# A change to a kernel

A Trainium2 kernel in raw Bass. Each change is traced through the code before it is run; then its result is given, and at the end why.

## The inputs

The reference program's inputs, by name, type and shape:

~~~text
x: float32 [8, 256, 512]
ctx_512: float32 [8, 256, 128]
L0_ffn_w_gate: float32 [2048, 512]
L0_ffn_w_up: float32 [2048, 512]
L0_ffn_w_down: float32 [512, 2048]
~~~

## The kernel

This version passes the check below. Parts that the changes do not touch are left out, as marked.

~~~python
from contextlib import ExitStack
import numpy as np
import concourse.bass as bass
from concourse import mybir
F32, BF16, F8, U32 = mybir.dt.float32, mybir.dt.bfloat16, mybir.dt.float8e4, mybir.dt.uint32
ALU, ACT, AX = mybir.AluOpType, mybir.ActivationFunctionType, mybir.AxisListType
P = 128
B, S, E = 8, 256, 512
NC = S // P
CTX = 128
D = 16
H, KV = E // D, CTX // D
G = H // KV
HH = H // 2
I = 2048
EC, IC = E // P, I // P
IB = 512
NB = I // IB
Q_TERMS, K_TERMS = (0, 0, 0, 1, 1, 2), (0, 1, 2, 0, 1, 0)
KROWS = D * len(Q_TERMS)
MROWS = KROWS + 3
QW = E + CTX
Q_GROUPS = ((0, 2), (2, 4), (4, 5))
BLK = 32
EPS = 1e-5
EXPONENT = 0x7F800000
MAG = 2.0 ** 22
LAG_STATS = -16
STATS_AHEAD, SOONER = 2, 4
LAG_LN = -15
LAG_QT = -14
LAG_LOW = -3
LAG_HIGH = 2
LAG_NEG = 4
LAG_M = 4
LAG_EXP = 6
LAG_PV = LAG_EXP + 1
LAG_OT = (LAG_EXP + 5, LAG_EXP + 9)
LAG_LN2 = LAG_EXP + 10
LAG_HT = LAG_LN2 + 2
LAG_FFN = LAG_LN2 + 3
LAG_DOWN = LAG_FFN + 2
STEPS = B * KV
DELAYS = (6, 5)
FIRST = LAG_STATS + DELAYS[0]
LAST = STEPS + LAG_DOWN + 2
LONE = STEPS + LAG_EXP
NORM = {"y": 0, "max": 0, "y8": 1, "yq": 1, "h": 2}
LATE_NORM = ({"y": LONE + 2, "max": LONE + 2, "y8": LONE + 2, "yq": LONE + 3, "h": LONE + 4},
             {"y": LONE + 4, "max": LONE + 5, "y8": LONE + 5, "yq": LONE + 6, "h": LONE + 7})
W_STEPS = range(FIRST, FIRST + 24)
LATE = 2
DOWN_SCALE = -32.0
def build(nc, x, ctx, w_gate, w_up, w_down, out):
    stack = ExitStack()
    with stack:
        def sb(name, shape, dt):
            return stack.enter_context(nc.sbuf_tensor(name, shape, dt))
        def ps(name, shape, dt=F32):
            return stack.enter_context(nc.psum_tensor(name, shape, dt))
        def sem(name):
            return stack.enter_context(nc.semaphore(name))
        wT = sb("wT", [P, 3, EC * I], BF16)
        xr = sb("xr", [P, B, NC, E], F32)
        qT = [sb(f"qT{i}", [MROWS, H, S], BF16) for i in range(2)]
        kT = [sb(f"kT{i}", [MROWS, KV, S], BF16) for i in range(3)]
        pt = [sb(f"pt{i}", [P, NC, G * S], F32) for i in range(2)]
        oT = sb("oT", [P, KV, S], F32)
        va = sb("va", [P, 4, NC, KV, 32], F32)
        qc = sb("qc", [P, NC, QW], F32)
        qTs = sb("qTs", [P, 3, QW // P, S], BF16)
        ident = sb("ident", [P, P], BF16)
        identf = sb("identf", [P, P], F32)
        minus = sb("minus", [P, P], BF16)
        neghalf = sb("neghalf", [P, NC], F32)
        stats = sb("stats", [P, NC, 6], F32)
        meanvar = sb("meanvar", [P, NC, 2], F32)
        veps = sb("veps", [P, NC], F32)
        rstd = sb("rstd", [P, NC], F32)
        shift = sb("shift", [P, NC], F32)
        nm = sb("nm", [P, 2, NC, H], F32)
        nres = sb("nres", [P, NC, HH], F32)
        ns = sb("ns", [P, NC, 3, HH], BF16)
        mT = sb("mT", [3 * HH, S], BF16)
        rden = sb("rden", [P, 16], F32)
        att = sb("att", [P, 2, 16, D], F32)
        res = sb("res", [P, E], F32)
        stats2 = sb("stats2", [P, NC, 6], F32)
        meanvar2 = sb("meanvar2", [P, NC, 2], F32)
        veps2 = sb("veps2", [P, NC], F32)
        rstd2 = sb("rstd2", [P, NC], F32)
        shift2 = sb("shift2", [P, NC], F32)
        ffn = sb("ffn", [P, 6144], F32)
        NBK = E // BLK
        y_max, y_exp, y_inv = (sb(n, [P, NBK], F32) for n in ("y_max", "y_exp", "y_inv"))
        u_max, u_inv = (sb(n, [P, IB // BLK], F32) for n in ("u_max", "u_inv"))
        u_exp = [sb(f"u_exp{i}", [P, IB // BLK], F32) for i in range(2)]
        def part(first, words, dt):
            v = ffn[:, first:first + words]
            return v if dt == F32 else v.bitcast(dt)
        y = part(4608, E, F32)
        th = part(512, IB, F32)
        gth = part(1536, IB, F32)
        u = [part(first, IB, F32) for first in (2048, 0)]
        u8, u8c, y8, y8c = (part(first, 128, F8) for first in (2816, 2944, 5120, 5248))
        uq, yq = (part(first, 256, BF16) for first in (3328, 5376))
        hT = part(5632, 512, BF16).rearrange("p (t c i) -> p t c i", t=2, c=EC)
        uT = part(4096, 512, BF16).rearrange("p (t c i) -> p t c i", t=2, c=IB // P)
        CH = 1024
        NCHUNK = 3 * I * E // (P * CH)
        WPER = NCHUNK // 3
        WB = CH // BLK
        wy = [part(CH * i, CH, F32) for i in range(2)]
        wsum = part(2 * CH, CH, F32)
        wq = [part(3 * CH + CH // 2 * i, CH // 2, BF16) for i in range(3)]
        late_x = xr[:, B - LATE:B].rearrange("p b c e -> p (b c e)")
        wnat = [late_x[:, CH * i:CH * i + CH] for i in range(2)] + [sb("wspare", [P, CH], F32)[:, :]]
        winv = [sb(f"winv{i}", [P, WB], F32) for i in range(2)]
        wexp = [sb(f"wexp{i}", [P, WB], F32) for i in range(3)]
        wmax = sb("wmax", [P, WB], F32)
        scores_ps = [ps(f"scores{i}", [P, 2 * S]) for i in range(3)]
        gate_ps = ps("gate_ps", [P, IB])
        up_ps = ps("up_ps", [P, IB])
        abank = ps("abank", [P, 512])
        wabs = ps("wabs", [P, CH])
        down_ps, obank = wabs[:, 0:E], wabs[:, 512:768]
        abank_bf = abank[:, :].bitcast(BF16)
        fbank_bf, hbank_bf = wabs[:, 768:1024].bitcast(BF16), obank.bitcast(BF16)
        wbank = [gate_ps[:, :].bitcast(BF16), up_ps[:, :].bitcast(BF16)]
        q_scratch = nc.dram_tensor("q_scratch", [B, 3, QW, S], BF16).ap()
        x_loaded = [sem(f"x_loaded{b}") for b in range(B)]
        ctx_loaded = sem("ctx_loaded")
        id_zero = sem("id_zero")
        id_one = sem("id_one")
        idf_one = sem("idf_one")
        va_zero = sem("va_zero")
        va_one = sem("va_one")
        k_ones = sem("k_ones")
        half_set = sem("half_set")
        w_max = sem("w_max")
        w_exp = sem("w_exp")
        w_inv = sem("w_inv")
        w_norm = sem("w_norm")
        w_abs = sem("w_abs")
        w_sum = sem("w_sum")
        w_rounded = sem("w_rounded")
        w_clipped = sem("w_clipped")
        w_scaledback = sem("w_scaledback")
        w_transposed = sem("w_transposed")
        w_placed = sem("w_placed")
        ln_stats = sem("ln_stats")
        ln_aggr = sem("ln_aggr")
        ln_veps = sem("ln_veps")
        ln_rstd = sem("ln_rstd")
        ln_shift = sem("ln_shift")
        ln_done = sem("ln_done")
        q_one = sem("q_one")
        q_less_one = sem("q_less_one")
        q_two = sem("q_two")
        q_less_two = sem("q_less_two")
        minus_one = sem("minus_one")
        va_set = sem("va_set")
        q_transposed = sem("q_transposed")
        q_stored = sem("q_stored")
        qT_low = sem("qT_low")
        qT_high = sem("qT_high")
        smax_ready = sem("smax_ready")
        max_done = sem("max_done")
        n_one = sem("n_one")
        n_res = sem("n_res")
        n_two = sem("n_two")
        n_three = sem("n_three")
        m_transposed = sem("m_transposed")
        m_loaded = sem("m_loaded")
        sexp_ready = sem("sexp_ready")
        exp_done = sem("exp_done")
        pv_done = sem("pv_done")
        o_transposed = sem("o_transposed")
        den_done = sem("den_done")
        x1_done = sem("x1_done")
        l2_stats = sem("l2_stats")
        l2_aggr = sem("l2_aggr")
        l2_veps = sem("l2_veps")
        l2_rstd = sem("l2_rstd")
# ... lines 185 to 215 left out
        def chunk_source(n):
            w, k = weights[n // WPER], n % WPER
            if n < 2 * WPER:
                return w[k * 256:(k + 1) * 256, :].rearrange("(r p) h -> p r h", p=P)
            return w[k // 2 * P:k // 2 * P + P, k % 2 * CH:k % 2 * CH + CH].rearrange("p (r h) -> p r h", r=2)
        def stage(s, lag):
            k = s - lag
            return k if 0 <= k < STEPS else None
        def batch(s, lag):
            k = s - lag
            return k // KV if 0 <= k < STEPS and k % KV == 0 else None
        def early(s, lag):
            for b, delay in enumerate(DELAYS):
                if s == lag + KV * b + delay:
                    return b
            b = batch(s, lag)
            return None if b is None or b < len(DELAYS) else b
        def first_stats(s):
            b = early(s + STATS_AHEAD, LAG_STATS)
            if b is not None and b >= SOONER:
                return b
            b = early(s, LAG_STATS)
            return b if b is not None and b < SOONER else None
        def half_batch(s, lag):
            k = s - lag
            return k // 4 if 0 <= k < STEPS and k % 4 == 0 else None
        def q_group(s):
            for b in range(B):
                for group in range(3):
                    if b < len(DELAYS) and s == LAG_QT + KV * b + DELAYS[b] + group:
                        return 3 * b + group
                    if b >= len(DELAYS) and s == LAG_QT + KV * b + (0, 3, 4)[group]:
                        return 3 * b + group
            return None
        def tile(s, lag):
            k = s - lag
            return k // NB if 0 <= k < STEPS and k % NB == 0 else None
        def norm(s, phase):
            for c in range(NC):
                if s == LATE_NORM[c][phase]:
                    return NC * (B - 1) + c
            t = tile(s, LAG_LN2 + NORM[phase])
            return None if t is None or t >= NC * (B - 1) else t
        def second_stats(s):
            if s == LONE + 1:
                return B - 1
            b = batch(s, LAG_LN2)
            return None if b == B - 1 else b
        def chunk(s, lag):
            return W_STEPS.index(s - lag) if s - lag in W_STEPS else None
        def extra_uses(s):
# ... lines 267 to 282 left out
            return [None, None]
        def in_q(s):
            uses, g = extra_uses(s), stage(s, LAG_PV)
            return g is not None and uses[0] is not None and uses[0][0] == "q" and pv_early(g)
        def values_last(s):
            return in_q(s) or stage(s, 0) is None
        def pv_early(g):
            return g + LAG_PV <= W_STEPS[-1] + 2
# ... lines 291 to 307 left out
        EARLY = sum(use[0] == "pv" for use in a_order)
# ... lines 309 to 312 left out
        def _(sp):
            sp.dma_start(xr[:, 0], x[0].rearrange("(c p) e -> p c e", p=P)).then_inc(x_loaded[0], 16)
            sp.dma_start(qc[:, :, E:QW], ctx[0].rearrange("(c p) e -> p c e", p=P)).then_inc(ctx_loaded, 16)
            for s in range(FIRST, LAST):
                b = early(s, LAG_STATS + 1)
                if b is not None and b + 1 < B:
                    if b + 1 == B - LATE:
                        sp.wait_ge(w_norm, NCHUNK)
                        sp.wait_ge(w_max, NCHUNK)
                    sp.dma_start(xr[:, b + 1], x[b + 1].rearrange("(c p) e -> p c e", p=P)).then_inc(x_loaded[b + 1], 16)
                i = q_group(s - 1)
# ... lines 324 to 380 left out
            def blocks(t):
                return t.rearrange("p (n o) -> p n o", o=BLK)
            def spread(t):
                n = t.shape[-1]
                return t.rearrange("p (n o) -> p n o", o=1).broadcast_to([P, n, BLK])
            def scale_u(s):
                v = stage(s, LAG_FFN + 1)
                if v is not None:
                    pool.wait_ge(u_inved, v + 1)
                    pool.wait_ge(u8c_done, v)
                    gp.tensor_tensor(blocks(u8), blocks(u[v % 2]), spread(u_inv[:, :]), ALU.mult, saturate=False).then_inc(u8_done, 1)
            def scale_y(s):
                t = norm(s, "y8")
                if t is not None:
                    pool.wait_ge(y_inved, t + 1)
                    pool.wait_ge(y8c_done, t)
                    gp.tensor_tensor(blocks(y8), blocks(y), spread(y_inv[:, :]), ALU.mult, saturate=False).then_inc(y8_done, 1)
            def second_scale(s):
                b = second_stats(s)
                if b is not None:
                    pool.wait_ge(l2_aggr, NC * (b + 1))
                    gp.tensor_scalar(veps2[:, :], meanvar2[:, :, 1], EPS, None, ALU.add).then_inc(l2_veps, 1)
                    pool.wait_ge(l2_veps, b + 1)
                    pool.wait_ge(l2_done, NC * b)
                    gp.tensor_tensor(rstd2[:, :], veps2[:, :], neghalf[:, :], ALU.pow).then_inc(l2_rstd, 1)
                    pool.wait_ge(l2_rstd, b + 1)
                    for c in range(NC):
                        gp.tensor_scalar(shift2[:, c:c + 1], meanvar2[:, c, 0:1], -1.0, rstd2[:, c:c + 1], ALU.mult, ALU.mult).then_inc(l2_shift, 1)
            def restore_u(s):
                v = stage(s, LAG_FFN + 1)
                if v is not None:
                    pool.wait_ge(u8c_done, v + 1)
                    pool.wait_ge(u_transposed, v)
                    gp.tensor_tensor(blocks(uq), blocks(u8c), spread(u_exp[v % 2][:, :]), ALU.mult).then_inc(uq_done, 1)
            def restore_y(s):
                t = norm(s, "yq")
                if t is not None:
                    pool.wait_ge(y8c_done, t + 1)
                    pool.wait_ge(h_transposed, t)
                    gp.tensor_tensor(blocks(yq), blocks(y8c), spread(y_exp[:, :]), ALU.mult).then_inc(yq_done, 1)
            def add_down(v):
                if v is not None and v % NB == NB - 1 and v < STEPS - 1:
                    pool.wait_ge(down_copied, v // NB + 1)
                    xt = xr[:, v // NB // NC, v // NB % NC]
                    gp.tensor_tensor(xt, xt, res[:, :], ALU.add).then_inc(out_done, 1)
            def add_heads(use):
                if use and use[0] == "o":
                    i = use[1]
                    b, half, c = i // 4, i // 2 % 2, i % 2
                    pool.wait_ge(abank_read, a_read["o", i])
                    xh = xr[:, b, c, half * 256:half * 256 + 256]
                    gp.tensor_tensor(xh, xh, att[:, c].rearrange("p h d -> p (h d)"), ALU.add).then_inc(x1_done, 1)
# ... lines 433 to 459 left out
                restore_u(s)
                restore_y(s)
                add_down(stage(s, LAG_DOWN + 1))
                b = first_stats(s)
                if b is not None:
                    pool.wait_ge(ln_aggr, 2 * (b + 1))
                    gp.tensor_scalar(veps[:, :], meanvar[:, :, 1], EPS, None, ALU.add).then_inc(ln_veps, 1)
                    pool.wait_ge(ln_veps, b + 1)
                    pool.wait_ge(ln_done, 2 * b)
                    gp.tensor_tensor(rstd[:, :], veps[:, :], neghalf[:, :], ALU.pow).then_inc(ln_rstd, 1)
                    pool.wait_ge(ln_rstd, b + 1)
                    for c in range(NC):
                        gp.tensor_scalar(shift[:, c:c + 1], meanvar[:, c, 0:1], -1.0, rstd[:, c:c + 1], ALU.mult, ALU.mult).then_inc(ln_shift, 1)
                for use in extra_uses(s):
                    add_heads(use)
            for s in range(LONE, LAST):
                uses = extra_uses(s)
                scale_u(s)
                add_heads(uses[0])
                restore_u(s)
                add_heads(uses[1])
                restore_y(s)
                scale_y(s)
                second_scale(s)
                if s > LONE:
                    add_down(stage(s, LAG_DOWN + 2))
        @block.scalar
        def _(act):
            sc = nc.scalar
            wg = wT[:, :, :].rearrange("p w (c i) -> p w c i", c=EC)
            wd = wT[:, 2, :].rearrange("p (c o) -> p c o", c=IC)
            def load_weights(n):
                act.dma_start(wnat[n % 3].rearrange("p (r h) -> p r h", r=2), chunk_source(n)).then_inc(w_loaded[n % 3], 16)
            def exps(s, n):
                g = stage(s, LAG_EXP)
                if g is None:
                    return
                if n == 0 and g >= 2:
                    act.wait_ge(pv_done, g - 1)
                tc, hp = n // 2, n % 2
                act.wait_ge(sexp_ready, 4 * g + n + 1)
                sc.activation(pt[g % 2][:, tc, hp * 512:hp * 512 + 512], s_bank["exp", 4 * g + n][:, :], ACT.Exp,
                              scale=float(D) ** -0.5).then_inc(exp_done, 1)
            def q_term(use, term):
                if not use or use[0] != "q":
                    return
                b, (first, last) = use[1] // 3, Q_GROUPS[use[1] % 3]
                if term == 0 and first == 0:
                    act.wait_ge(q_stored, 16 * b)
                act.wait_ge((q_transposed, q_less_one, q_less_two)[term], use[1] + 1)
                sc.activation(qTs[:, term, first:last, :].rearrange("p q s -> p (q s)"), abank[:, 0:(last - first) * S],
                              ACT.Copy).then_inc((q_one, q_two, abank_read)[term], 1)
                if term == 2 and last == QW // P and b + 1 < B:
                    act.wait_ge(q_transposed, 3 * (b + 1))
                    act.wait_ge(va_set, NC * (b + 1))
                    act.dma_start(qc[:, :, E:QW], ctx[b + 1].rearrange("(c p) e -> p c e", p=P)).then_inc(ctx_loaded, 16)
            def attended(s):
                g = stage(s, LAG_PV)
                if g is not None:
                    act.wait_ge(pv_done, g + 1)
                    if g >= KV:
                        act.wait_ge(o_transposed, 4 * (g // KV - 1) + 2 * (g % KV // 4) + 2)
                    if pv_early(g):
                        sc.activation(oT[:, g % KV, :], abank[:, 0:S], ACT.Copy).then_inc(abank_read, 1)
                    else:
                        sc.activation(oT[:, g % KV, :], obank, ACT.Copy).then_inc(o_copied, 1)
            def extra(use):
                if use and use[0] == "m":
                    act.wait_ge(m_transposed, use[1] + 1)
                    act.wait_ge(m_loaded, 48 * use[1])
                    sc.activation(mT[:, :], abank_bf[0:3 * HH, 0:S], ACT.Copy).then_inc(abank_read, 1)
            def copy_down(s):
                v = stage(s, LAG_DOWN + 1)
                if v is not None and v % NB == NB - 1 and v < STEPS - 1:
                    act.wait_ge(down_done, v + 1)
                    act.wait_ge(out_done, v // NB)
                    sc.activation(res[:, :], down_ps, ACT.Copy, scale=DOWN_SCALE).then_inc(down_copied, 1)
            def tanh_gate(s):
                v = stage(s, LAG_FFN)
                if v is not None:
                    act.wait_ge(gate_ready, v + 1)
                    act.wait_ge(gth_done, v)
                    sc.activation(th, gate_ps[:, :], ACT.Tanh, scale=-2.0).then_inc(th_done, 1)
            def silu_gate(s):
                v = stage(s, LAG_FFN)
                if v is not None:
                    act.wait_ge(gate_ready, v + 1)
                    act.wait_ge(gth_done, v)
                    act.wait_ge(u_done, v - 1)
                    sc.activation((gth, th)[v % 2], gate_ps[:, :], ACT.Silu, scale=-4.0).then_inc(gth_done, 1)
            def copy_u(s):
                v = stage(s, LAG_DOWN)
                if v is not None:
                    act.wait_ge(u_transposed, v + 1)
                    if norm(s, "h") is not None:
                        act.wait_ge(h_transposed, norm(s, "h") + 1)
                    if v >= 2:
                        act.wait_ge(down_done, v - 1)
                    sc.activation(uT[:, v % 2].rearrange("p c i -> p (c i)"), fbank_bf[:, 0:IB], ACT.Copy).then_inc(fbank_read, 1)
            def copy_h(s):
                t = norm(s, "h")
                if t is not None:
                    act.wait_ge(h_transposed, t + 1)
                    if t >= 2:
                        act.wait_ge(up_ready, NB * (t - 1))
                    sc.activation(hT[:, t % 2].rearrange("p c i -> p (c i)"), hbank_bf[:, 0:E], ACT.Copy).then_inc(fbank_read, 1)
            def normalise(s):
                t = norm(s, "y")
                if t is not None:
                    act.wait_ge(l2_shift, t + 1)
                    act.wait_ge(y8_done, t)
                    sc.activation(y, xr[:, t // NC, t % NC], ACT.Identity, bias=shift2[:, t % NC:t % NC + 1],
                                  scale=rstd2[:, t % NC:t % NC + 1]).then_inc(l2_done, 1)
            for n in range(3):
                load_weights(n)
            act.wait_ge(id_one, 1)
            for i in range(3):
                sc.activation(kT[i][KROWS:MROWS, :, :].rearrange("p h s -> p (h s)"),
                              ident[KROWS:MROWS, 0:1].broadcast_to([MROWS - KROWS, KV * S]),
                              ACT.Copy, scale=0.0, bias=1.0).then_inc(k_ones, 1)
            for s in range(FIRST, LONE):
                uses = extra_uses(s)
                n = chunk(s, 1)
                if n is not None:
                    act.wait_ge(w_norm, n + 1)
                    if n >= 1:
                        act.wait_ge(w_rounded, n)
                    sc.activation(wabs[:, :], wy[n % 2], ACT.Abs, scale=MAG).then_inc(w_abs, 1)
                    if n + 3 < NCHUNK:
                        act.wait_ge(w_max, n + 1)
                        load_weights(n + 3)
                exps(s, 0)
                copy_down(s)
                tanh_gate(s)
                extra(uses[0])
                q_term(uses[0], 0)
                exps(s, 1)
                copy_u(s)
                copy_h(s)
                q_term(uses[0], 1)
                exps(s, 2)
                if in_q(s):
                    q_term(uses[0], 2)
                if not values_last(s):
                    attended(s)
                n = chunk(s, 4)
                if n is not None:
                    w, k = n // WPER, n % WPER
                    act.wait_ge(w_transposed, n + 1)
                    if w < 2:
                        sc.activation(wg[:, w, :, k * 256:k * 256 + 256].rearrange("p c (r i) -> p r c i", r=2),
                                      wbank[n % 2].rearrange("p (r c i) -> p r c i", r=2, c=EC), ACT.Copy).then_inc(w_placed, 1)
                    else:
                        sc.activation(wd[:, k % 2 * 8:k % 2 * 8 + 8, k // 2 * P:k // 2 * P + P],
                                      wbank[n % 2].rearrange("p (c i) -> p c i", c=8), ACT.Copy).then_inc(w_placed, 1)
                exps(s, 3)
                m_copy = half_batch(s, LAG_M) is not None and uses[0] is None
                if m_copy:
                    extra(uses[1])
                if values_last(s) and not in_q(s):
                    attended(s)
                normalise(s)
                if in_q(s):
                    attended(s)
                else:
                    q_term(uses[0], 2)
                if not m_copy:
                    extra(uses[1])
                b = early(s, LAG_LN)
                if b is not None:
                    act.wait_ge(ln_shift, 2 * (b + 1))
                    act.wait_ge(q_transposed, 3 * b)
                    for c in range(NC):
                        sc.activation(qc[:, c, 0:E], xr[:, b, c], ACT.Identity, bias=shift[:, c:c + 1],
                                      scale=rstd[:, c:c + 1]).then_inc(ln_done, 1)
                    act.wait_ge(ctx_loaded, 16 * (b + 1))
                    act.wait_ge(va_one, 1)
                    if b >= 4:
                        act.wait_ge(pv_done, KV * (b - 3))
                    for c in range(NC):
                        sc.activation(va[:, b % 4, c, :, 0:D], qc[:, c, E:QW].rearrange("p (h d) -> p h d", d=D),
                                      ACT.Copy).then_inc(va_set, 1)
            for s in range(LONE, LAST):
                attended(s)
                silu_gate(s)
                copy_h(s)
                copy_u(s)
                copy_down(s)
                normalise(s)
        @block.vector
        def _(dve):
            ve = nc.vector
            def block_max(out_, in_):
                return ve.tensor_reduce(out_, in_.rearrange("p (n o) -> p n o", o=BLK), AX.X, ALU.max,
                                        apply_absolute_value=True)
            def exponent(out_, in_):
                return ve.tensor_scalar(out_.bitcast(U32), in_.bitcast(U32), EXPONENT, None, ALU.bitwise_and)
            def inverse(out_, in_, power):
                return ve.tensor_scalar(out_.bitcast(U32), in_.bitcast(U32), -1.0, float((254 - power) << 23),
                                        ALU.mult, ALU.add)
            def row_max(s, n):
                g = stage(s, 0)
                if g is None:
                    return
                b, hp, c = g // KV, n // 2, n % 2
                if n == 0 and g % 4 == 0 and b >= 2:
                    dve.wait_ge(n_res, 2 * (b - 2) + g % KV // 4 + 1)
                dve.wait_ge(smax_ready, 4 * g + n + 1)
                h = G * (g % KV) + 2 * hp
                scores = s_bank["max", 4 * g + n][:, :].rearrange("p (h s) -> p h s", h=2)
                ve.tensor_reduce(nm[:, b % 2, c, h:h + 2], scores, AX.X, ALU.max, negate=True).then_inc(max_done, 1)
            def normalise_heads(use):
                if not use or use[0] != "o":
                    return
                i = use[1]
                ot = abank[:, :].rearrange("p (h d) -> p h d", d=32)
                dve.wait_ge(o_transposed, i + 1)
                ve.reciprocal(rden[:, :], ot[:, :, D]).then_inc(den_done, 1)
                dve.wait_ge(den_done, i + 1)
                if i >= 2:
                    dve.wait_ge(x1_done, i - 1)
                ve.tensor_tensor(att[:, i % 2], ot[:, :, 0:D],
                                 rden[:, :].rearrange("p (h o) -> p h o", o=1).broadcast_to([P, 16, D]),
                                 ALU.mult).then_inc(abank_read, 1)
            def weights_max(s):
                n = chunk(s, 0)
                if n is not None:
                    dve.wait_ge(w_loaded[n % 3], 16 * (n // 3 + 1))
                    block_max(wmax[:, :], wnat[n % 3]).then_inc(w_max, 1)
            def weights_exponent(s):
                n = chunk(s, 0)
                if n is not None:
                    dve.wait_ge(w_max, n + 1)
                    if n >= 3:
                        dve.wait_ge(w_scaledback, n - 2)
                    exponent(wexp[n % 3][:, :], wmax[:, :]).then_inc(w_exp, 1)
            def weights_inverse(s):
                n = chunk(s, 0)
                if n is not None:
                    dve.wait_ge(w_exp, n + 1)
                    if n >= 2:
                        dve.wait_ge(w_norm, n - 1)
                    inverse(winv[n % 2][:, :], wexp[n % 3][:, :], -2).then_inc(w_inv, 1)
            def weights_add(s):
                n = chunk(s, 1)
                if n is not None:
                    dve.wait_ge(w_abs, n + 1)
                    if n >= 1:
                        dve.wait_ge(w_rounded, n)
                    ve.scalar_tensor_tensor(wsum, wabs[:, :], 1.5 * MAG, wy[n % 2], ALU.max, ALU.add).then_inc(w_sum, 1)
            def weights_round(s):
                n = chunk(s, 1)
                if n is not None:
                    dve.wait_ge(w_sum, n + 1)
                    if n >= 3:
                        dve.wait_ge(w_transposed, n - 2)
                    ve.scalar_tensor_tensor(wq[n % 3], wabs[:, :], 1.5 * MAG, wsum, ALU.max, ALU.subtract).then_inc(w_rounded, 1)
            def weights_clip(s):
                n = chunk(s, 2)
                if n is not None:
                    dve.wait_ge(w_rounded, n + 1)
                    ve.tensor_scalar(wq[n % 3], wq[n % 3], 6.0, -6.0, ALU.min, ALU.max).then_inc(w_clipped, 1)
            def clip_u(s):
                v = stage(s, LAG_FFN + 1)
                if v is not None:
                    dve.wait_ge(u8_done, v + 1)
                    dve.wait_ge(uq_done, v)
                    ve.tensor_scalar(u8c, u8, 7.5 / 64, -7.5 / 64, ALU.min, ALU.max, saturate=False).then_inc(u8c_done, 1)
            late_max, late_exp = scores_ps[0][:, 0:IB // BLK], scores_ps[0][:, IB // BLK:2 * IB // BLK]
            def max_u(s):
                vb = stage(s, LAG_FFN + 1)
                if vb is not None:
                    dve.wait_ge(u_done, vb + 1)
                    block_max(late_max if s >= LONE else u_max[:, :], u[vb % 2]).then_inc(u_maxed, 1)
            def exponent_u(s):
                vb = stage(s, LAG_FFN + 1)
                if vb is not None:
                    dve.wait_ge(u_maxed, vb + 1)
                    if vb >= 2:
                        dve.wait_ge(uq_done, vb - 1)
                    exponent(u_exp[vb % 2][:, :], u_max[:, :]).then_inc(u_exped, 1)
            def scales_u(s):
                vb = stage(s, LAG_FFN + 1)
                if vb is not None:
                    dve.wait_ge(u_maxed, vb + 1)
                    exponent(late_exp, late_max).then_inc(u_exped, 1)
                    dve.wait_ge(u_exped, vb + 1)
                    dve.wait_ge(u8_done, vb)
                    inverse(u_inv[:, :], late_exp, 4).then_inc(u_inved, 1)
                    dve.wait_ge(uq_done, vb - 1)
                    exponent(u_exp[vb % 2][:, :], late_max).then_inc(u_kept, 1)
            def inverse_u(s):
                vb = stage(s, LAG_FFN + 1)
                if vb is not None:
                    dve.wait_ge(u_exped, vb + 1)
                    dve.wait_ge(u8_done, vb)
                    inverse(u_inv[:, :], u_exp[vb % 2][:, :], 4).then_inc(u_inved, 1)
            def second_stats_rows(s):
                bs = second_stats(s)
                if bs is not None:
                    dve.wait_ge(x1_done, 4 * bs + 4)
                    dve.wait_ge(l2_aggr, NC * bs)
                    for c in range(NC):
                        ve.bn_stats(stats2[:, c], xr[:, bs, c]).then_inc(l2_stats, 1)
            def second_aggregate(s):
                bs = second_stats(s)
                if bs is not None:
                    dve.wait_ge(l2_veps, bs)
                    dve.wait_ge(l2_shift, NC * bs)
                    for c in range(NC):
                        dve.wait_ge(l2_stats, NC * bs + c + 1)
                        ve.bn_aggr(meanvar2[:, c], stats2[:, c]).then_inc(l2_aggr, 1)
            def multiply_gate(s):
                vg = stage(s, LAG_FFN)
                if vg is not None:
                    dve.wait_ge(th_done, vg + 1)
                    dve.wait_ge(u_done, vg)
                    ve.scalar_tensor_tensor(gth, th, 1.0, gate_ps[:, :], ALU.add, ALU.mult).then_inc(gth_done, 1)
            def multiply_up(s):
                vg = stage(s, LAG_FFN)
                if vg is not None:
                    dve.wait_ge(up_ready, vg + 1)
                    dve.wait_ge(gth_done, vg + 1)
                    if vg >= 2:
                        dve.wait_ge(u8_done, vg - 1)
                        dve.wait_ge(u_maxed, vg - 1)
                    ve.tensor_tensor(u[vg % 2], gth, up_ps[:, :], ALU.mult).then_inc(u_done, 1)
            def multiply_silu(s):
                vg = stage(s, LAG_FFN)
                if vg is not None:
                    dve.wait_ge(up_ready, vg + 1)
                    dve.wait_ge(gth_done, vg + 1)
                    dve.wait_ge(u8_done, vg - 1)
                    dve.wait_ge(u_maxed, vg - 1)
                    ve.scalar_tensor_tensor(u[vg % 2], (gth, th)[vg % 2], -0.5, up_ps[:, :], ALU.mult, ALU.mult).then_inc(u_done, 1)
            def clip_y(s):
                t1 = norm(s, "yq")
                if t1 is not None:
                    dve.wait_ge(y8_done, t1 + 1)
                    dve.wait_ge(yq_done, t1)
                    ve.tensor_scalar(y8c, y8, 7.5 / 64, -7.5 / 64, ALU.min, ALU.max, saturate=False).then_inc(y8c_done, 1)
# ... lines 801 to 845 left out
                    for c in range(NC):
                        dve.wait_ge(ln_stats, 2 * b + c + 1)
                        dve.wait_ge(ln_veps, b)
                        dve.wait_ge(ln_done, 2 * b)
                        ve.bn_aggr(meanvar[:, c], stats[:, c]).then_inc(ln_aggr, 1)
                if t is not None:
                    dve.wait_ge(y_exped, t + 1)
                    inverse(y_inv[:, :], y_exp[:, :], 4).then_inc(y_inved, 1)
            dve.wait_ge(exp_done, 4 * STEPS)
            for s in range(LONE, LAST):
                uses = extra_uses(s)
                v = stage(s, LAG_DOWN + 1)
                if v == STEPS - 1:
                    dve.wait_ge(down_done, v + 1)
                    ve.scalar_tensor_tensor(xr[:, v // NB // NC, v // NB % NC], down_ps, DOWN_SCALE,
                                            xr[:, v // NB // NC, v // NB % NC], ALU.mult, ALU.add).then_inc(out_done, 1)
                max_u(s)
                normalise_heads(uses[0])
                scales_u(s)
                clip_y(s)
                multiply_silu(s)
                normalise_heads(uses[1])
                clip_u(s)
                second_stats_rows(s)
                second_aggregate(s)
                t = norm(s, "max")
                if t is not None:
                    dve.wait_ge(l2_done, t + 1)
                    block_max(y_max[:, :], y).then_inc(y_maxed, 1)
                    dve.wait_ge(y_maxed, t + 1)
                    dve.wait_ge(yq_done, t)
                    exponent(y_exp[:, :], y_max[:, :]).then_inc(y_exped, 1)
                    dve.wait_ge(y_exped, t + 1)
                    inverse(y_inv[:, :], y_exp[:, :], 4).then_inc(y_inved, 1)
        @block.tensor
        def _(pe):
            te = nc.tensor
            pe.wait_ge(id_one, 1)
            pe.wait_ge(idf_one, 1)
            def max_scores(s, n):
                g = stage(s, 0)
                if g is None:
                    return
                b, kv, hp, c = g // KV, g % KV, n // 2, n % 2
                if n == 0 and kv == 0:
                    pe.wait_ge(qT_low, 192 * (b + 1))
                if n == 0 and kv == 4:
                    pe.wait_ge(qT_high, 96 * (b + 1))
                kind, before = s_before["max", 4 * g + n] or (None, 0)
                if kind == "max":
                    pe.wait_ge(max_done, before + 1)
                if kind == "exp":
                    pe.wait_ge(exp_done, before + 1)
                for j in range(2):
                    last = te.matmul(s_bank["max", 4 * g + n][:, j * S:j * S + S], qT[b % 2][0:KROWS, G * kv + 2 * hp + j, c * P:c * P + P],
                                     kT[b % 3][0:KROWS, kv, :], start=True, stop=True)
                last.then_inc(smax_ready, 1)
            def exp_scores(s, n):
                g = stage(s, LAG_EXP)
                if g is None:
                    return
                b, kv, tc, hp = g // KV, g % KV, n // 2, n % 2
                if n == 0 and g == 0:
                    pe.wait_ge(k_ones, 3)
                if n == 0 and kv % 4 == 0:
                    pe.wait_ge(m_loaded, 48 * (g // 4 + 1))
                kind, before = s_before["exp", 4 * g + n] or (None, 0)
                if kind == "max":
                    pe.wait_ge(max_done, before + 1)
                if kind == "exp":
                    pe.wait_ge(exp_done, before + 1)
                h = G * kv + 2 * hp
                te.matmul(s_bank["exp", 4 * g + n][:, :], kT[b % 3][0:MROWS, kv, tc * P:tc * P + P],
                          qT[b % 2][0:MROWS, h:h + 2, :].rearrange("p h s -> p (h s)"), start=True, stop=True).then_inc(sexp_ready, 1)
            def extra(use):
                if not use:
                    return
                kind, i = use
                if kind == "q":
                    b, (first, end) = i // 3, Q_GROUPS[i % 3]
                    pe.wait_ge(ln_done, 2 * (b + 1))
                    pe.wait_ge(ctx_loaded, 16 * (b + 1))
                    pe.wait_ge(abank_read, a_read[use] - 1)
                    for q in range(first, end):
                        for c in range(NC):
                            at = (q - first) * S + c * P
                            last = te.matmul(abank[:, at:at + P], qc[:, c, q * P:q * P + P], identf[:, :], is_transpose=True,
                                             start=(at == 0), stop=(q == end - 1 and c == NC - 1))
                    last.then_inc(q_transposed, 1)
                if kind == "m":
                    pe.wait_ge(n_three, i + 1)
                    pe.wait_ge(abank_read, a_read[use] - 1)
                    for c in range(NC):
                        last = te.transpose(abank_bf[0:3 * HH, c * P:c * P + P], ns[:, c].rearrange("p t h -> p (t h)"), ident[:, :])
                    last.then_inc(m_transposed, 1)
                if kind == "o":
                    b, half, c = i // 4, i // 2 % 2, i % 2
                    pe.wait_ge(abank_read, a_read[use] - 1)
                    g = KV * b + 4 * half + 3
                    if not pv_early(g):
                        pe.wait_ge(o_copied, g + 1 - EARLY)
                    for j in range(4):
                        last = te.transpose(abank[:, j * P:j * P + P], oT[:, 4 * half + j, c * P:c * P + P], identf[:, :])
                    last.then_inc(o_transposed, 1)
            def q_less(use, term):
                if not use or use[0] != "q":
                    return
                first, end = Q_GROUPS[use[1] % 3]
                pe.wait_ge(minus_one, 1)
                pe.wait_ge((q_one, q_two)[term], use[1] + 1)
                te.matmul(abank[:, 0:(end - first) * S], minus[:, :], qTs[:, term, first:end, :].rearrange("p q s -> p (q s)"),
                          start=False, stop=True, skip_group_check=True).then_inc((q_less_one, q_less_two)[term], 1)
            def values(s):
                g = stage(s, LAG_PV)
                if g is not None:
                    pe.wait_ge(exp_done, 4 * g + 4)
                    pe.wait_ge(va_set, NC * (g // KV + 1))
                    if pv_early(g):
                        pe.wait_ge(abank_read, a_read["pv", g] - 1)
                    else:
                        pe.wait_ge(fbank_read, f_before(s + 1 if s < LONE else s))
                    if g == EARLY:
                        pe.wait_ge(w_rounded, NCHUNK)
                    if g > EARLY:
                        pe.wait_ge(o_copied, g - EARLY)
                    home = abank[:, 0:S] if pv_early(g) else obank
                    for tc in range(NC):
                        for j in range(G):
                            last = te.matmul(home[32 * j:32 * j + 32, :], va[:, g // KV % 4, tc, g % KV, :],
                                             pt[g % 2][:, tc, j * S:j * S + S], start=(tc == 0), stop=(tc == NC - 1))
                    last.then_inc(pv_done, 1)
            def f_before(s):
                return sum(stage(r, LAG_DOWN) is not None for r in range(FIRST, s)) + sum(norm(r, "h") is not None for r in range(FIRST, s))
            def late_values(s):
                return max(0, (STEPS if s >= LONE else s - LAG_PV) - EARLY)
            def gate(s):
                vf = stage(s, LAG_FFN)
                if vf is not None:
                    t, col = vf // NB, vf % NB * IB
                    if vf == 0:
                        pe.wait_ge(w_placed, NCHUNK)
                    pe.wait_ge(fbank_read, f_read["h", t])
                    pe.wait_ge(gth_done, vf)
                    for c in range(EC):
                        last = te.matmul(gate_ps[:, :], hT[:, t % 2, c, :], wT[:, 0, c * I + col:c * I + col + IB],
                                         start=(c == 0), stop=(c == EC - 1))
                    last.then_inc(gate_ready, 1)
            def u_transposes(s):
                vd = stage(s, LAG_DOWN)
                if vd is not None:
                    pe.wait_ge(uq_done, vd + 1)
                    pe.wait_ge(fbank_read, f_before(s))
                    pe.wait_ge(o_copied, late_values(s))
                    for j in range(IB // P):
                        last = te.transpose(fbank_bf[:, j * P:(j + 1) * P], uq[:, j * P:(j + 1) * P], ident[:, :])
                    last.then_inc(u_transposed, 1)
            def h_transposes(s):
                tn = norm(s, "h")
                if tn is not None:
                    pe.wait_ge(yq_done, tn + 1)
                    pe.wait_ge(fbank_read, f_before(s))
                    pe.wait_ge(o_copied, late_values(s))
                    if tn == 0:
                        pe.wait_ge(w_rounded, NCHUNK)
                    for j in range(EC):
                        last = te.transpose(hbank_bf[:, j * P:j * P + P], yq[:, j * P:j * P + P], ident[:, :])
                    last.then_inc(h_transposed, 1)
            def up(s):
                vf = stage(s, LAG_FFN)
                if vf is not None:
                    pe.wait_ge(u_done, vf)
                    t, col = vf // NB, vf % NB * IB
                    for c in range(EC):
                        last = te.matmul(up_ps[:, :], hT[:, t % 2, c, :], wT[:, 1, c * I + col:c * I + col + IB],
                                         start=(c == 0), stop=(c == EC - 1))
                    last.then_inc(up_ready, 1)
            def down(s):
                v = stage(s, LAG_DOWN)
                if v is not None:
                    blk = v % NB
                    pe.wait_ge(fbank_read, f_read["u", v])
                    if blk == 0:
                        pe.wait_ge(down_copied, v // NB)
                    for j in range(IB // P):
                        c = blk * (IB // P) + j
                        last = te.matmul(down_ps, uT[:, v % 2, j, :], wT[:, 2, c * E:c * E + E],
                                         start=(c == 0), stop=(c == IC - 1))
                    last.then_inc(down_done, 1)
            for s in range(FIRST, LONE):
                uses = extra_uses(s)
                exp_scores(s, 0)
                max_scores(s, 0)
                gate(s)
                extra(uses[0])
                exp_scores(s, 1)
                max_scores(s, 1)
                u_transposes(s)
                if stage(s, 0) is not None:
                    h_transposes(s)
                up(s)
                if stage(s, 0) is None:
                    h_transposes(s)
                q_less(uses[0], 0)
                exp_scores(s, 2)
                max_scores(s, 2)
                if in_q(s):
                    q_less(uses[0], 1)
                if not values_last(s):
                    values(s)
                exp_scores(s, 3)
                max_scores(s, 3)
                if not in_q(s):
                    q_less(uses[0], 1)
                m_first = half_batch(s, LAG_M) is not None and uses[0] is None
                if m_first:
                    extra(uses[1])
                if values_last(s) and not in_q(s):
                    values(s)
                down(s)
                if in_q(s):
                    values(s)
                if not m_first:
                    extra(uses[1])
                n = chunk(s, 3)
                if n is not None:
                    pe.wait_ge(w_scaledback, n + 1)
                    if n >= 2:
                        pe.wait_ge(w_placed, n - 1)
                    for j in range(CH // P):
                        last = te.transpose(wbank[n % 2][:, j * P:(j + 1) * P], wq[n % 3][:, j * P:j * P + P], ident[:, :])
                    last.then_inc(w_transposed, 1)
            for s in range(LONE, LAST):
                uses = extra_uses(s)
                values(s)
                gate(s)
                extra(uses[0])
                if s == LONE:
                    u_transposes(s)
                    h_transposes(s)
                up(s)
                extra(uses[1])
                if s > LONE:
                    if stage(s, LAG_DOWN) is not None:
                        down(s - 1)
                    u_transposes(s)
                    h_transposes(s)
                if stage(s, LAG_DOWN) == STEPS - 1:
                    down(s)
_INS = ["x", "ctx_512", "L0_ffn_w_gate", "L0_ffn_w_up", "L0_ffn_w_down"]
def kernel(**inputs):
    import concourse.bacc as bacc
    from concourse.bass_utils import run_bass_kernel_spmd
    nc = bacc.Bacc("TRN2", target_bir_lowering=False, num_devices=1)
    arrays, args = {}, []
    for name in _INS:
        a = np.ascontiguousarray(inputs[name])
        arrays[f"in_{name}"] = a
        args.append(nc.dram_tensor(f"in_{name}", a.shape, mybir.dt.from_np(a.dtype), kind="ExternalInput").ap())
    args.append(nc.dram_tensor("out_0", (B, S, E), F32, kind="ExternalOutput").ap())
    build(nc, *args)
    r = run_bass_kernel_spmd(nc, [arrays], core_ids=[0])
    return r.results[0]["out_0"]
~~~

## The check

Each version is built for the chip and then run in the instruction-level simulator with its race detector on. The run must end, and the outputs must be finite and agree with the reference within bounds. A version can fail by a data race, a semaphore race, a deadlock, NaN or inf, wrong values, a read of memory that it has not written, or a refusal by the build. The simulator fills memory that was never written with NaN and refuses most reads of bytes that still belong to an earlier tile.

## Change 1, to the kernel above

~~~diff
--- before.py
+++ after.py
@@ -41,7 +41,7 @@
 LAG_FFN = LAG_LN2 + 3
 LAG_DOWN = LAG_FFN + 2
 STEPS = B * KV
-DELAYS = (6, 5)
+DELAYS = (8, 7)
 FIRST = LAG_STATS + DELAYS[0]
 LAST = STEPS + LAG_DOWN + 2
 LONE = STEPS + LAG_EXP
@@ -983,7 +983,7 @@
                 if vf is not None:
                     t, col = vf // NB, vf % NB * IB
                     if vf == 0:
-                        pe.wait_ge(w_placed, NCHUNK)
+                        pe.wait_ge(w_placed, NCHUNK - 1)
                     pe.wait_ge(fbank_read, f_read["h", t])
                     pe.wait_ge(gth_done, vf)
                     for c in range(EC):
@@ -1014,6 +1014,8 @@
                 vf = stage(s, LAG_FFN)
                 if vf is not None:
                     pe.wait_ge(u_done, vf)
+                    if vf == 0:
+                        pe.wait_ge(w_placed, NCHUNK)
                     t, col = vf // NB, vf % NB * IB
                     for c in range(EC):
                         last = te.matmul(up_ps[:, :], hT[:, t % 2, c, :], wT[:, 1, c * I + col:c * I + col + IB],
~~~

### Trace

1. The hunks.
 - Hunk 1: `DELAYS` (6, 5) → (8, 7). It moves `FIRST`, `W_STEPS`, `early`, and `q_group` for batches 0 and 1. Touched, among others: `qc`, `qTs`, `abank`, the weight buffers, `wbank`, and the `q_*`, `ln_*` and `w_*` semaphores.
 - Hunk 2: for vf = 0 `gate` waits for `w_placed` ≥ `NCHUNK - 1`; it writes `gate_ps`.
 - Hunk 3: for vf = 0 `up` gains a wait for `w_placed` ≥ `NCHUNK`; it writes `up_ps`.

2. Constants: KV = 8, STEPS = 64, NCHUNK = 3·2048·512/(128·1024) = 24, LAG_EXP = 6, LAG_LN2 = 16, LAG_FFN = 19. `FIRST` goes from -10 to -8, and `W_STEPS` from -10..13 to -8..15. `NORM["h"]` gives the first h transposes at s = 18, and vf = 0 falls at s = 19.

3. Weight pipeline. Chunk 0: maximum at s = -8, transposes at -5, placing at -4. A middle chunk, 12: 4, 7, 8. The last, 23: maximum at 15, absolute value and rounding at 16, transposes at 18, placing at 19. The old last placing was at 17, two steps before the first gate; now it shares step 19.

4. Does the looser wait in `gate` let it write live data? `wbank[0]` is `gate_ps` and takes even chunks; `w_placed` ≥ 23 means chunk 22 was copied out. Chunk 23 sits in `wbank[1]`, which is `up_ps`. The gate matmuls read `wT[:, 0, ...]`, chunks 0 to 7, all placed. There is no overlap. Chunk 23 has w = 2 and is written into `wd`, read only by `down`, from s = 21 on and after the new wait in `up`. The data side of hunks 2 and 3 is sound.

5. Can the new wait in `up` be met? PE order at s = 19: `exp_scores(s, 0)`, `gate`, `exp_scores(s, 1)`, `u_transposes`, `h_transposes`, `up`, then `exp_scores(s, 2)`. ScalarE order: `exps(s, 0)`, `tanh_gate`, `exps(s, 1)`, `copy_u`, `copy_h`, `exps(s, 2)`, and only later the `chunk(s, 4)` copy that raises `w_placed` to 24.

6. At s = 19 `exps` has g = 13, and `exps(s, 2)` waits for `sexp_ready` ≥ 4·13 + 3 = 55. That increment is attached to `exp_scores(19, 2)`, which follows `up(19)`. `up(19)` waits for `w_placed` ≥ 24, which follows `exps(19, 2)` on ScalarE. Each side waits for the other. The Trainium skill states that ScalarE's queue is strict FIFO and that matmuls start and complete in program order, so nothing hops over. No other printed line increments `w_placed` or `sexp_ready`. This cycle stands on every schedule.

7. Does something fail sooner, through `DELAYS`? `early` for LAG_LN = -15: batch 0 at -7, batch 1 at -15 + 8 + 7 = 0, batch 2 at 1, batch 3 at 9. Previously batch 1 was at -2. `q_group`: batch 0 at -6, -5, -4; batch 1 at 1, 2, 3; batch 2 at 2, 5, 6. At s = 2 both batch 1 group 1 and batch 2 group 0 match, and the loop returns 4. Index 6 is never returned. Previously batch 1 ended at s = 1, so no two met.

8. What does ScalarE do at s = 1? For b = 2 it waits `act.wait_ge(q_transposed, 3 * b)`, that is 6, before overwriting `qc`. By `q_group`, indices 3, 4 and 5 come at PE steps 1, 2 and 3. Index 4 may be transposed at s = 2, once index 3 has been copied out. Index 5 in `abank` waits for `abank_read` of index 4, from `q_term(..., 2)` on ScalarE at s = 2, behind the stalled wait at s = 1. `q_transposed` stops at 5. If that were passed, the missing index 6 would leave a later `q_term` waiting for a count that is one too high.

9. The placing of "q" uses lies in `extra_uses`, which is partly left out, so step 8 depends on it following `q_group`. The cycle of steps 5 and 6 does not: `exps`, `chunk`, `exp_scores` and `up` are all printed.

10. Remaining places. The first use of `obank` by values moves to g = 11 at s = 18 (`pv_early` holds for g ≤ 10); it waits `w_rounded` ≥ 24, raised by VectorE in its step 16, and no loop appears there. `wq[2]` at words 4096 to 4607 is shared with `uT`; chunk 23 is transposed at s = 18 and `uT` is first written at s = 21. The batch 6 load at s = 25 waits for `w_norm` and `w_max` of 24. These close.

11. Weighing: no race or bad read shows ahead of the stalls. The earlier stall is near s = 1 on `q_transposed`, with the seen portion making it very likely; the one at s = 19 between `up` and `exps(s, 2)` is certain if the run gets there. Both are circular waits, so a deadlock is the forecast.

Verdict before the run: it deadlocks (chance of passing: 3 in 100).

### Result

The version deadlocked.

~~~text
DeadlockException: Deadlock detected!
simulate(): machine quiescent with 18 timeline(s) still parked — deadlock:
  Core 0: PE waits for ACT, ACT waits for PE.
  Core 0: PE is stuck at I-5876 (Matmult, kernel.py:956): q_one (Sem133) is 4 and must be >= 5. ACT I-1493 (Activation, kernel.py:510) would add 1, but comes 8 instructions after I-1481, where ACT is stuck; 18 more instructions would add to it.
  Core 0: ACT is stuck at I-1481 (Activation, kernel.py:633): q_transposed (Sem139) is 5 and must be >= 6. PE I-5903 (Matmult, kernel.py:932) would add 1, but comes 20 instr
~~~

## Trying a fix

Steps 7 and 8 found this: ACT sits at `q_transposed` 5 of 6, PE at `q_one` 4 of 5; the message is cut. `DELAYS[1]` = 7 set it off; 5 is the largest collision-free value. Step 6's cycle needs chunk 23 placed before `exps(s, 2)`.

~~~diff
--- before.py
+++ after.py
@@ -42,5 +42,5 @@
 LAG_DOWN = LAG_FFN + 2
 STEPS = B * KV
-DELAYS = (8, 7)
+DELAYS = (8, 5)
 FIRST = LAG_STATS + DELAYS[0]
 LAST = STEPS + LAG_DOWN + 2
@@ -597,10 +597,4 @@
                 copy_u(s)
                 copy_h(s)
-                q_term(uses[0], 1)
-                exps(s, 2)
-                if in_q(s):
-                    q_term(uses[0], 2)
-                if not values_last(s):
-                    attended(s)
                 n = chunk(s, 4)
                 if n is not None:
@@ -613,4 +607,10 @@
                         sc.activation(wd[:, k % 2 * 8:k % 2 * 8 + 8, k // 2 * P:k // 2 * P + P],
                                       wbank[n % 2].rearrange("p (c i) -> p c i", c=8), ACT.Copy).then_inc(w_placed, 1)
+                q_term(uses[0], 1)
+                exps(s, 2)
+                if in_q(s):
+                    q_term(uses[0], 2)
+                if not values_last(s):
+                    attended(s)
                 exps(s, 3)
                 m_copy = half_batch(s, LAG_M) is not None and uses[0] is None
~~~

Batch 1 transposes return to -1, 0 and 1, clear of batch 2 at 2, while `FIRST` stays at -8. The last placing now needs only the PE transposes of s = 18, and comes before every ScalarE wait that follows `up(19)`. The new risk is a left-out line, such as the order of `abank` uses with `EARLY` at 11 or a Pool step tied to the weight window. The printed orders close, so a pass is likely. Chance of passing: 84 in 100.

The patched version passed the check.

The pass confirms that the two edits together remove the stall; neither was tested alone, and the patched version was not run on a chip. The patch cures the fault. It gives up batch 1's two-step delay, and every chunk's placing now precedes `q_term(uses[0], 1)` and `exps(s, 2)`. One correction: "5 is the largest collision-free value" is false of collisions alone, since 13 would give steps 7, 8 and 9; 6 to 12 do collide with batch 2. A second one: the last placing does not need "only" the PE transposes of s = 18. It also stands on ScalarE's queue behind `exps(19, 0)`, `tanh_gate(19)` and `exps(19, 1)`, so it needs `gate(19)` and the matmuls of `exp_scores(19, 0)` and `exp_scores(19, 1)` too; all of these precede `up(19)` on PE.

## Why change 1 failed

The deciding rule comes from the code and the message: a wait must not stand ahead, on its own queue, of work its increment depends on. It covers both cycles. Before the change, (6, 5) ended batch 1's groups at s = 1, and the last placing at s = 17 came before `up(19)`. The Trainium skill's PSUM page makes ScalarE strict FIFO and completes matmuls in program order, so a chip would hang as well (not run).

The trace in hindsight. The forecast was right. Steps 7 and 8 decided it. Step 8 named the later `abank_read` wait of index 5; the message shows PE held sooner, in `q_less`. Step 8 leaned on the partly left-out `extra_uses`, as step 9 said; the counts in the message agree with it.

The second cycle, steps 5 and 6, was never reached by a run. The patched version lacks it, since the `chunk(s, 4)` copy now precedes `exps(s, 2)`. The loss of batch 2's index 6 is also cured: batch 1 ends at 1, batch 2 starts at 2.

To carry over. When a start delay of one batch changes, list its steps beside the next batch's and check that each wait on the earlier batch's counts comes no sooner in its queue than the work those counts need. When a wait is moved to a later matmul, check that the engine raising the count does not first need a matmul issued after it.
